# A change to a kernel

A Trainium2 kernel in raw Bass. Each change is traced through the code before it is run; then its result is given, and at the end why.

## The kernel

This version passes the check below. Parts that the changes do not touch are left out, as marked.

~~~python
import concourse.bass as bass
from concourse import mybir
from contextlib import ExitStack
def flamingo_gated_layer(
    nc: bass.Bass,
    x: bass.AP,
    ctx: bass.AP,
    g_xattn: bass.AP,
    g_ffn: bass.AP,
    Wq: bass.AP,
    Wk: bass.AP,
    Wv: bass.AP,
    Wskip: bass.AP,
    c1_w: bass.AP,
    c2_w: bass.AP,
    w1: bass.AP,
    w2t: bass.AP,
    out: bass.AP,
):
# ... lines 20 to 25 left out
    P = 128
    B, C, N = x.shape
    M = ctx.shape[2]
    R = c1_w.shape[0]
    F = w1.shape[0]
    BLK = 32
    TILES = B * C // P
    PAIR = P // C
    ND = N // P
    NF = F // P
    GF = 4
    GROUPS = [(g, min(GF, NF - g)) for g in range(0, NF, GF)]
    NG = len(GROUPS)
# ... lines 39 to 44 stand in the diff
    w1_rows = w1.rearrange("(k p) n -> p k n", p=P)
    w2_rows = w2t.rearrange("(k p) n -> p k n", p=P)
    c2_rows = c2_w.rearrange("(k p) r -> p k r", p=P)
    stack = ExitStack()
    with stack:
        def sb(name, shape, dt=f32):
            return stack.enter_context(nc.sbuf_tensor(name, shape, dt))
        def bank(name):
            return stack.enter_context(nc.psum_tensor(name, [P, 512], f32))
        def sem(name):
            return stack.enter_context(nc.semaphore(name))
        w1T_hi = sb("w1T_hi", [P, ND, F], f32r)
        w1T_lo = sb("w1T_lo", [P, ND, F], f32r)
# ... lines 58 to 65 stand in the diff
        WT_lo = sb("WT_lo", [P, 2, P], f32r)
        ident = sb("ident", [P, P])
# ... lines 68 to 92 stand in the diff
        probs = sb("probs", [P, ND, PAIR, M])
        PT_hi = sb("PT_hi", [P, PAIR, N], f32r)
        PT_lo = sb("PT_lo", [P, PAIR, N], f32r)
        stats2 = sb("stats2", [P, 6])
        mv2 = sb("mv2", [P, 2])
        rstd2 = sb("rstd2", [P, 1])
        xf = sb("xf", [P, N])
        xfT_hi = sb("xfT_hi", [P, ND, P], f32r)
        xfT_lo = sb("xfT_lo", [P, ND, P], f32r)
        t_parts = sb("t_parts", [P, P], f32r)
        blk_max = sb("blk_max", [P, GW // BLK])
        is_max = sb("is_max", [P, GW], bf16)
        first = sb("first", [P, 2, GW], bf16)
        h = sb("h", [P, 2, GW])
# ... lines 107 to 113 stand in the diff
        ffn_ps = bank("ffn")
# ... lines 115 to 124 stand in the diff
        consts_ready = sem("consts_ready")
        tanh_ready = sem("tanh_ready")
        wprod_ready = sem("wprod_ready")
        whi_ready = sem("whi_ready")
        wlo_ready = sem("wlo_ready")
# ... lines 130 to 137 stand in the diff
        c2_top_ready = sem("c2_top_ready")
        c2_parts_ready = sem("c2_parts_ready")
# ... lines 140 to 147 stand in the diff
        up_lo_ready = sem("up_lo_ready")
        ctx_hi_ready = sem("ctx_hi_ready")
        ctx_lo_ready = sem("ctx_lo_ready")
        AV_done = sem("AV_done")
        AV_hi_ready = sem("AV_hi_ready")
        AV_lo_ready = sem("AV_lo_ready")
# ... lines 154 to 161 left out
        xattn_done = sem("xattn_done")
# ... lines 163 to 165 left out
        var1_ready = sem("var1_ready")
# ... lines 167 to 173 left out
        t_hi_ready = sem("t_hi_ready")
        t_ready = sem("t_ready")
# ... lines 176 to 182 left out
        hT_hi_ready = sem("hT_hi_ready")
        hT_lo_ready = sem("hT_lo_ready")
        ffn_done = sem("ffn_done")
        out_ready = sem("out_ready")
# ... lines 187 to 194 stand in the diff
            return buf[:, bass.ds(t, 1), :].rearrange("p o w -> p (o w)")
        def three_passes(ps, lhs_hi, lhs_lo, rhs_hi, rhs_lo, start=True, stop=True):
            nc.tensor.matmul(ps, lhs_hi, rhs_hi, start=start, stop=False)
            nc.tensor.matmul(ps, lhs_hi, rhs_lo, start=False, stop=False)
            return nc.tensor.matmul(ps, lhs_lo, rhs_hi, start=False, stop=stop)
        block = stack.enter_context(nc.Block())
# ... lines 201 to 250 stand in the diff
                pool.wait_ge(var2_ready, t + 1)
                nc.gpsimd.tensor_tensor(rstd2[:], rstd2[:], minus_half[:], ALU.pow).then_inc(rstd2_ready, 1)
            def up_low(t):
                pool.wait_ge(up_hi_ready, t + 1)
                nc.gpsimd.tensor_tensor(up_lo[:], up[:], up_hi[:].bitcast(f32), ALU.subtract).then_inc(up_lo_ready, 1)
            def normalise(t):
                for half in range(2):
                    pool.wait_ge(inv_sum_ready, t * 2 + half + 1)
                    js = slice(half * ND // 2, (half + 1) * ND // 2)
                    cols = slice(half * ND * PAIR // 2, (half + 1) * ND * PAIR // 2)
# ... lines 261 to 306 stand in the diff
                    for jj in range(ND // 2):
                        for b in range(PAIR):
                            j = half * ND // 2 + jj
                            col = j * PAIR + b
                            at = (jj * PAIR + b) * M
                            last = nc.scalar.activation(probs[:, j, b, :], att_ps[half][:, at:at + M], ACT.Exp,
                                                        bias=neg_max[:, col:col + 1],
                                                        accum_out=row_sum[:, col:col + 1])
                    last.then_inc(exp_ready, 1)
            def PT_high(t):
                for b in range(PAIR):
                    act.wait_ge(probs_turned, t * 2 + b + 1)
                    nc.scalar.activation(PT_hi[:, b, :], att_ps[b][:], ACT.Copy).then_inc(PT_hi_ready, 1)
            def xfT_high(t):
                act.wait_ge(xf_turned, t + 1)
# ... lines 322 to 366 stand in the diff
        @block.vector
        def _(dve):
# ... lines 369 to 396 stand in the diff
                    w = ND * PAIR // 2
                    nc.vector.tensor_reduce(neg_max[:, half * w:(half + 1) * w],
                                            att_ps[half][:].rearrange("p (k m) -> p k m", m=M), AX.X, ALU.max,
                                            negate=True).then_inc(neg_max_ready, 1)
            def inv_sums(t):
                for half in range(2):
                    w = ND * PAIR // 2
                    dve.wait_ge(exp_ready, t * 2 + half + 1)
                    nc.vector.reciprocal(inv_sum[:, half * w:(half + 1) * w], row_sum[:, half * w:(half + 1) * w]
                                         ).then_inc(inv_sum_ready, 1)
            def PT_low(t):
                for b in range(PAIR):
                    dve.wait_ge(PT_hi_ready, t * 2 + b + 1)
                    nc.vector.tensor_tensor(PT_lo[:, b, :], att_ps[b][:], PT_hi[:, b, :].bitcast(f32), ALU.subtract
                                            ).then_inc(PT_lo_ready, 1)
            def x2_step(t):
# ... lines 413 to 422 stand in the diff
                dve.wait_ge(rstd2_ready, t + 1)
                nc.vector.tensor_scalar(xf[:], at_tile(rows, t), mv2[:, 0:1], rstd2[:], ALU.subtract, ALU.mult).then_inc(xf_ready, 1)
            def xfT_low(t):
                dve.wait_ge(xfT_hi_ready, t + 1)
# ... lines 427 to 436 stand in the diff
                blocks = inter_ps[g % 2][:, 0:w].rearrange("p (b i) -> p b i", i=BLK)
                nc.vector.tensor_reduce(blk_max[:, 0:w // BLK], blocks, AX.X, ALU.max).then_inc(blk_max_ready, 1)
                dve.wait_ge(blk_max_ready, n + 1)
# ... lines 440 to 445 stand in the diff
            def mask(t, g):
                w = GROUPS[g][1] * P
                n = t * NG + g
                dve.wait_ge(H_done, n + 1)
                dve.wait_ge(first_ready, n + 1)
                nc.vector.scalar_tensor_tensor(h[:, g % 2, 0:w], first[:, g % 2, 0:w], 1.0, H_ps[g % 2][:, 0:w],
                                               ALU.is_equal, ALU.mult).then_inc(h_ready, 1)
            def hT_low(t, g):
                w = GROUPS[g][1] * P
                dve.wait_ge(hT_hi_ready, t * NG + g + 1)
                nc.vector.scalar_tensor_tensor(hT_lo[:, g % 2, 0:w], turn_ps[:, 0:w], 0.0, hT_hi[:, g % 2, 0:w].bitcast(f32),
                                               ALU.max, ALU.subtract).then_inc(hT_lo_ready, 1)
            def result(t):
# ... lines 459 to 524 stand in the diff
            choose(t, 0)
            choose(t, 1)
            for g in range(NG):
                mask(t, g)
                hT_low(t, g)
                if g + 2 < NG:
                    choose(t, g + 2)
            result(t)
        @block.tensor
        def _(pe):
# ... lines 535 to 553 stand in the diff
                for b in range(PAIR):
                    for j in range(ND):
                        last = nc.tensor.transpose(att_ps[b][:, j * P:(j + 1) * P], probs[:, j, b, :], ident[:])
                    last.then_inc(probs_turned, 1)
            def xattn(t):
                pe.wait_ge(PT_lo_ready, t * 2 + 1)
# ... lines 560 to 566 stand in the diff
                pe.wait_ge(xf_ready, t + 1)
                for d in range(ND):
                    last = nc.tensor.transpose(H_ps[0][:, d * P:(d + 1) * P], xf[:, d * P:(d + 1) * P], ident[:])
                last.then_inc(xf_turned, 1)
# ... lines 571 to 579 stand in the diff
                if g == 0:
                    pe.wait_ge(t_ready, t + 1)
                if g >= 2:
                    pe.wait_ge(is_max_ready, t * NG + g - 1)
                nc.tensor.matmul(inter_ps[g % 2][:, 0:n * P], t_parts[:], c2T[:, k0 * P:(k0 + n) * P],
                                 start=True, stop=True).then_inc(inter_done, 1)
            def H(t, g):
                k0, n = GROUPS[g]
                fs = slice(k0 * P, (k0 + n) * P)
                if g >= 2:
                    pe.wait_ge(h_ready, t * NG + g - 1)
                for d in range(ND):
                    last = three_passes(H_ps[g % 2][:, 0:n * P], xfT_hi[:, d, :], xfT_lo[:, d, :], w1T_hi[:, d, fs], w1T_lo[:, d, fs],
                                        d == 0, d == ND - 1)
                last.then_inc(H_done, 1)
            def turn_h(t, g):
                pe.wait_ge(h_ready, t * NG + g + 1)
                if g >= 1:
                    pe.wait_ge(hT_lo_ready, t * NG + g)
                for k in range(GROUPS[g][1]):
                    ks = slice(k * P, (k + 1) * P)
                    last = nc.tensor.transpose(turn_ps[:, ks], h[:, g % 2, ks], ident[:])
                last.then_inc(h_turned, 1)
# ... lines 603 to 631 stand in the diff
                for k in range(n):
                    last = nc.tensor.transpose(inter_ps[g % 2][:, k * P:(k + 1) * P],
# ... lines 634 to 678 stand in the diff
            inter(t, 0)
            inter(t, 1)
            H(t, 0)
            H(t, 1)
            for g in range(NG):
                turn_h(t, g)
                if g + 2 < NG:
                    inter(t, g + 2)
                    H(t, g + 2)
                down(t, g)
_INS = ['x', 'ctx_1024', 'g_xattn', 'g_ffn', 'L0_xattn_Wq', 'L0_xattn_Wk', 'L0_xattn_Wv', 'L0_xattn_Wskip',
# ... lines 690 to 705 left out
~~~

## The check

Each version is built for the chip and then run in the instruction-level simulator with its race detector on. The run must end, and the outputs must be finite and agree with the reference within bounds. A version can fail by a data race, a semaphore race, a deadlock, NaN or inf, wrong values, a read of memory that it has not written, or a refusal by the build. The simulator fills memory that was never written with NaN and refuses most reads of bytes that still belong to an earlier tile.

## Change 1, to the kernel above

~~~diff
--- before.py
+++ after.py
@@ -39,6 +39,8 @@
     GW = GF * P
     EPS = 1e-5
     REP = P // R
+    W1_SLOTS = TILES - 1
+    W2_SLOTS = 4
     x_rows = x.rearrange("(t b) c n -> (b c) t n", b=PAIR)
     out_rows = out.rearrange("(t b) c n -> (b c) t n", b=PAIR)
     ctx_rows = ctx.rearrange("(t b) c m -> (b c) t m", b=PAIR)
@@ -58,8 +60,7 @@
         w2_hi = sb("w2_hi", [P, NF, N], f32r)
         w2_lo = sb("w2_lo", [P, NF, N], f32r)
         c2T = sb("c2T", [P, F], f32r)
-        c1T_hi = sb("c1T_hi", [P, ND * P], f32r)
-        c1T_lo = sb("c1T_lo", [P, ND * P], f32r)
+        c1T_parts = sb("c1T_parts", [P, ND, 2, P // 2], f32r)
         G_hi = sb("G_hi", [P, P], f32r)
         G_lo = sb("G_lo", [P, P], f32r)
         WT_hi = sb("WT_hi", [P, 2, P], f32r)
@@ -68,25 +69,31 @@
         doubling = sb("doubling", [P, GW], bf16)
         minus_half = sb("minus_half", [P, 1])
         eps = sb("eps", [P, 1])
+        over_n = sb("over_n", [P, 1])
+        minus_over_n = sb("minus_over_n", [P, 1])
         gates = sb("gates", [P, 2])
         tanh_g = sb("tanh_g", [P, 2])
+        W_in = sb("W_in", [P, 4, C])
         W_bd = sb("W_bd", [P, 4, P])
         c2_raw = sb("c2_raw", [P, NF, R])
-        c2_top = sb("c2_top", [P, NF, R], f32r)
-        c2_parts = sb("c2_parts", [P, NF + 1, 4, R])
-        w2_stage = sb("w2_stage", [P, 2, N])
+        w2_stage = sb("w2_stage", [P, W2_SLOTS, N])
         rows = sb("rows", [P, TILES, N])
-        stats1 = sb("stats1", [P, 6])
-        mv1 = sb("mv1", [P, 2])
+        x_sum = sb("x_sum", [P, 1])
+        neg_mean = sb("neg_mean", [P, 1])
+        square_sum = sb("square_sum", [P, 1])
+        var_eps = sb("var_eps", [P, 1])
         rstd1 = sb("rstd1", [P, 1])
+        centred = sb("centred", [P, N])
         up = sb("up", [P, N])
         up_hi = sb("up_hi", [P, N], f32r)
         up_lo = sb("up_lo", [P, N], f32r)
         ctx_all = sb("ctx_all", [P, TILES, M])
-        ctx_hi = sb("ctx_hi", [P, PAIR * M], f32r)
-        ctx_lo = sb("ctx_lo", [P, PAIR * M], f32r)
-        AV_hi = sb("AV_hi", [P, 4, P], f32r)
-        AV_lo = sb("AV_lo", [P, 4, P], f32r)
+        ctx_hi = sb("ctx_hi", [P, M], f32r)
+        ctx_lo = sb("ctx_lo", [P, M], f32r)
+        A_hi = sb("A_hi", [P, PAIR * M], f32r)
+        A_lo = sb("A_lo", [P, PAIR * M], f32r)
+        v_hi = sb("v_hi", [P, 2 * PAIR, C], f32r)
+        v_lo = sb("v_lo", [P, 2 * PAIR, C], f32r)
         neg_max = sb("neg_max", [P, ND * PAIR])
         row_sum = sb("row_sum", [P, ND * PAIR])
         inv_sum = sb("inv_sum", [P, ND * PAIR])
@@ -107,7 +114,7 @@
         hT_hi = sb("hT_hi", [P, 2, GW], f32r)
         hT_lo = sb("hT_lo", [P, 2, GW], f32r)
         c1_rep = xf
-        w1_stage = h
+        c2_parts = h[:].rearrange("p a b -> p (a b)")[:, 0:(NF + 1) * 4 * R].rearrange("p (k a r) -> p k a r", a=4, r=R)
         inter_ps = [bank("inter0"), bank("inter1")]
         H_ps = [bank("H0"), bank("H1")]
         turn_ps = bank("turn")
@@ -115,10 +122,12 @@
         att_ps = [bank("att0"), bank("att1")]
         s_x = [sem("x0_in"), sem("xrest_in")]
         s_small = sem("small_in")
-        s_c = sem("c_in")
+        s_c1 = sem("c1_in")
+        s_c2 = sem("c2_in")
+        s_g = sem("gates_in")
         s_ctx = sem("ctx_in")
-        s_w1 = [sem("w1_even_in"), sem("w1_odd_in")]
-        s_w2 = [sem("w2_even_in"), sem("w2_odd_in")]
+        s_w1 = [sem(f"w1_slot{n}_in") for n in range(W1_SLOTS)]
+        s_w2 = [sem(f"w2_slot{n}_in") for n in range(W2_SLOTS)]
         s_out = sem("out_written")
         zeroed = sem("zeroed")
         ident_ready = sem("ident_ready")
@@ -130,8 +139,10 @@
         w1_turned = sem("w1_turned")
         w1_hi_ready = sem("w1_hi_ready")
         w1_lo_ready = sem("w1_lo_ready")
+        W_bd_ready = sem("W_bd_ready")
         w2_hi_ready = sem("w2_hi_ready")
-        w2_lo_ready = sem("w2_lo_ready")
+        w2_lo_even_ready = sem("w2_lo_even_ready")
+        w2_lo_odd_ready = sem("w2_lo_odd_ready")
         c1_turned = sem("c1_turned")
         c1_hi_ready = sem("c1_hi_ready")
         c1_lo_ready = sem("c1_lo_ready")
@@ -140,8 +151,10 @@
         c2_turned = sem("c2_turned")
         c2_ready = sem("c2_ready")
         consts2_ready = sem("consts2_ready")
-        stats1_ready = sem("stats1_ready")
-        mv1_ready = sem("mv1_ready")
+        x_sum_ready = sem("x_sum_ready")
+        neg_mean_ready = sem("neg_mean_ready")
+        centred_ready = sem("centred_ready")
+        square_sum_ready = sem("square_sum_ready")
         rstd1_ready = sem("rstd1_ready")
         up_ready = sem("up_ready")
         up_hi_ready = sem("up_hi_ready")
@@ -187,8 +200,11 @@
         def wait_past(eng, semaphore, n):
             if not isinstance(n, int) or n > 0:
                 eng.wait_ge(semaphore, n)
+        CONSTS = 9
         def flat(buf):
             return buf[:].rearrange("p a b -> p (a b)")
+        def flat2(ap):
+            return ap.rearrange("p a b -> p (a b)")
         def chunks(ps):
             return ps[:].rearrange("p (d f) -> p d f", d=ND)
         def at_tile(buf, t):
@@ -201,50 +217,54 @@
         @block.sync
         def _(sp):
             sp.dma_start(rows[:, 0, :], x_rows[:, 0, :]).then_inc(s_x[0], 16)
-            sp.wait_ge(zeroed, 1)
             for n, w in enumerate((Wk, Wq, Wv, Wskip)):
                 for b in range(PAIR):
-                    sp.dma_start(W_bd[b * C:(b + 1) * C, n, b * C:(b + 1) * C], w).then_inc(s_small, 16)
+                    sp.dma_start(W_in[b * C:(b + 1) * C, n, :], w).then_inc(s_small, 16)
             sp.dma_start(ctx_all[:], ctx_rows).then_inc(s_ctx, 16)
-            def load_w1(k, slot):
-                sp.dma_start(w1_stage[:, slot, :], w1_rows[:, bass.ds(k, 1), :].rearrange("p o n -> p (o n)")
-                             ).then_inc(s_w1[slot], 16)
-            def load_w2(k, slot):
-                sp.dma_start(w2_stage[:, slot, :], w2_rows[:, bass.ds(k, 1), :].rearrange("p o n -> p (o n)")
-                             ).then_inc(s_w2[slot], 16)
-            for slot in range(2):
-                load_w1(slot, slot)
-            for slot in range(2):
-                load_w2(slot, slot)
-            sp.dma_start(rows[:, 1:, :], x_rows[:, 1:, :]).then_inc(s_x[1], 16)
-            with sp.Fori(1, NF // 2) as i:
-                for slot in range(2):
-                    sp.wait_ge(w1_turned, i * 2 + slot - 1)
-                    load_w1(i * 2 + slot, slot)
-                for slot in range(2):
-                    sp.wait_ge(w2_lo_ready, i * 2 + slot - 1)
-                    load_w2(i * 2 + slot, slot)
+            for k in range(NF):
+                slot = k % W1_SLOTS
+                if k >= W1_SLOTS:
+                    sp.wait_ge(w1_turned, k - W1_SLOTS + 1)
+                sp.dma_start(rows[:, 1 + slot, :], w1_rows[:, k, :]).then_inc(s_w1[slot], 16)
+            for k in range(NF):
+                slot = k % W2_SLOTS
+                if k >= W2_SLOTS:
+                    sp.wait_ge(w2_lo_odd_ready if k % 2 else w2_lo_even_ready, (k - W2_SLOTS) // 2 + 1)
+                sp.dma_start(w2_stage[:, slot, :], w2_rows[:, k, :]).then_inc(s_w2[slot], 16)
+                if k == 7:
+                    sp.wait_ge(w1_turned, NF)
+                    sp.dma_start(rows[:, 1, :], x_rows[:, 1, :]).then_inc(s_x[1], 16)
+            sp.dma_start(rows[:, 2:, :], x_rows[:, 2:, :]).then_inc(s_x[1], 16)
             with sp.Fori(0, TILES) as t:
                 sp.wait_ge(out_ready, t + 1)
                 sp.dma_start(out_rows[:, bass.ds(t, 1), :], rows[:, bass.ds(t, 1), :]).then_inc(s_out, 16)
             sp.wait_ge(s_out, 16 * TILES)
         @block.gpsimd
         def _(pool):
-            nc.gpsimd.memset(W_bd[:], 0.0).then_inc(zeroed, 1)
             nc.gpsimd.memset(ident[:], 0.0).then_inc(zeroed, 1)
             nc.gpsimd.memset(minus_half[:], -0.5).then_inc(consts_ready, 1)
             nc.gpsimd.memset(eps[:], EPS).then_inc(consts_ready, 1)
-            nc.gpsimd.memset(ctx_hi[:].bitcast(f32), 0.0).then_inc(consts_ready, 1)
-            nc.gpsimd.memset(ctx_lo[:].bitcast(f32), 0.0).then_inc(consts_ready, 1)
+            nc.gpsimd.memset(over_n[:], 1.0 / N).then_inc(consts_ready, 1)
+            nc.gpsimd.memset(minus_over_n[:], -1.0 / N).then_inc(consts_ready, 1)
             nc.gpsimd.memset(c2_parts[:, NF, :, :], 0.0).then_inc(consts_ready, 1)
-            pool.wait_ge(zeroed, 2)
+            for buf in (A_hi[:], A_lo[:], v_hi[:], v_lo[:]):
+                nc.gpsimd.memset(buf.bitcast(f32), 0.0).then_inc(consts_ready, 1)
+            pool.wait_ge(zeroed, 1)
             nc.gpsimd.affine_select(out=ident[:], in_=ident[:], compare_op=ALU.not_equal, fill=1.0, base=0,
                                     pattern=[[-1, P]], channel_multiplier=1).then_inc(ident_ready, 1)
+            def mean1(t):
+                pool.wait_ge(x_sum_ready, t + 1)
+                nc.gpsimd.tensor_tensor(neg_mean[:], x_sum[:], minus_over_n[:], ALU.mult).then_inc(neg_mean_ready, 1)
             def rstd1_step(t):
-                pool.wait_ge(mv1_ready, t + 1)
-                nc.gpsimd.tensor_tensor(rstd1[:], mv1[:, 1:2], eps[:], ALU.add).then_inc(var1_ready, 1)
-                pool.wait_ge(var1_ready, t + 1)
-                nc.gpsimd.tensor_tensor(rstd1[:], rstd1[:], minus_half[:], ALU.pow).then_inc(rstd1_ready, 1)
+                pool.wait_ge(square_sum_ready, t + 1)
+                nc.gpsimd.tensor_tensor(var_eps[:], square_sum[:], over_n[:], ALU.mult).then_inc(var1_ready, 1)
+                pool.wait_ge(var1_ready, t * 2 + 1)
+                nc.gpsimd.tensor_tensor(var_eps[:], var_eps[:], eps[:], ALU.add).then_inc(var1_ready, 1)
+                pool.wait_ge(var1_ready, t * 2 + 2)
+                nc.gpsimd.tensor_tensor(rstd1[:], var_eps[:], minus_half[:], ALU.pow).then_inc(rstd1_ready, 1)
+            def ctx_low(t):
+                pool.wait_ge(ctx_hi_ready, t + 1)
+                nc.gpsimd.tensor_tensor(ctx_lo[:], at_tile(ctx_all, t), ctx_hi[:].bitcast(f32), ALU.subtract).then_inc(ctx_lo_ready, 1)
             def rstd2_step(t):
                 pool.wait_ge(mv2_ready, t + 1)
                 nc.gpsimd.tensor_tensor(rstd2[:], mv2[:, 1:2], eps[:], ALU.add).then_inc(var2_ready, 1)
@@ -261,46 +281,56 @@
                     pr = probs[:, js, :, :].rearrange("p j b m -> p (j b) m")
                     nc.gpsimd.tensor_tensor(pr, pr, inv_sum[:, cols].unsqueeze(2).to_broadcast([P, ND * PAIR // 2, M]),
                                             ALU.mult).then_inc(probs_ready, 1)
-            pool.wait_ge(consts_ready, 5)
+            def w2_low(k):
+                slot = k % W2_SLOTS
+                pool.wait_ge(w2_hi_ready, k + 1)
+                nc.gpsimd.tensor_tensor(w2_lo[:, k, :], w2_stage[:, slot, :], w2_hi[:, k, :].bitcast(f32),
+                                        ALU.subtract).then_inc(w2_lo_even_ready, 1)
+            pool.wait_ge(consts_ready, CONSTS)
+            mean1(0)
+            ctx_low(0)
             rstd1_step(0)
             up_low(0)
             normalise(0)
+            for k in (0, 2):
+                w2_low(k)
             rstd2_step(0)
-            with pool.Fori(0, NF // 2) as i:
-                for slot in range(2):
-                    k = i * 2 + slot
-                    pool.wait_ge(s_w2[slot], i * 16 + 16)
-                    nc.gpsimd.tensor_copy(at_tile(w2_hi, k), w2_stage[:, slot, :]).then_inc(w2_hi_ready, 1)
-                    pool.wait_ge(w2_hi_ready, k + 1)
-                    nc.gpsimd.tensor_tensor(at_tile(w2_lo, k), w2_stage[:, slot, :], at_tile(w2_hi, k).bitcast(f32),
-                                            ALU.subtract).then_inc(w2_lo_ready, 1)
+            for k in range(4, NF, 2):
+                w2_low(k)
             with pool.Fori(1, TILES) as t:
+                ctx_low(t)
+                mean1(t)
                 rstd1_step(t)
                 up_low(t)
                 normalise(t)
                 rstd2_step(t)
         @block.scalar
         def _(act):
-            act.dma_start(c2_raw[:], c2_rows).then_inc(s_c, 16)
+            act.dma_start(c2_raw[:], c2_rows).then_inc(s_c2, 16)
             for r in range(REP):
-                act.dma_start(c1_rep[r * R:(r + 1) * R, :], c1_w).then_inc(s_c, 16)
-            act.dma_start(gates[:, 0:1], g_xattn.unsqueeze(0).to_broadcast([P, 1])).then_inc(s_c, 16)
-            act.dma_start(gates[:, 1:2], g_ffn.unsqueeze(0).to_broadcast([P, 1])).then_inc(s_c, 16)
-            act.wait_ge(s_c, 16 * (3 + REP))
-            nc.scalar.activation(tanh_g[:], gates[:], ACT.Tanh).then_inc(tanh_ready, 1)
-            def up_high(t):
+                act.dma_start(c1_rep[r * R:(r + 1) * R, :], c1_w).then_inc(s_c1, 16)
+            act.dma_start(gates[:, 0:1], g_xattn.unsqueeze(0).to_broadcast([P, 1])).then_inc(s_g, 16)
+            act.dma_start(gates[:, 1:2], g_ffn.unsqueeze(0).to_broadcast([P, 1])).then_inc(s_g, 16)
+            def norm1(t):
+                nc.scalar.activation(centred[:], at_tile(rows, t), ACT.Copy, accum_out=x_sum[:]).then_inc(x_sum_ready, 1)
+                ctx_high(t)
+                act.wait_ge(neg_mean_ready, t + 1)
+                nc.scalar.activation(centred[:], centred[:], ACT.Identity, bias=neg_mean[:]).then_inc(centred_ready, 1)
+                act.wait_ge(centred_ready, t + 1)
+                nc.scalar.activation(up[:], centred[:], ACT.Square, accum_out=square_sum[:]).then_inc(square_sum_ready, 1)
+                act.wait_ge(rstd1_ready, t + 1)
+                nc.scalar.activation(up[:], centred[:], ACT.Copy, scale=rstd1[:]).then_inc(up_ready, 1)
                 act.wait_ge(up_ready, t + 1)
-                wait_past(act, xattn_done, t)
                 nc.scalar.activation(up_hi[:], up[:], ACT.Copy).then_inc(up_hi_ready, 1)
             def ctx_high(t):
-                wait_past(act, AV_done, t)
-                for b in range(PAIR):
-                    rs, cs = slice(b * C, (b + 1) * C), slice(b * M, (b + 1) * M)
-                    last = nc.scalar.activation(ctx_hi[rs, cs], at_tile(ctx_all, t)[rs, :], ACT.Copy)
-                last.then_inc(ctx_hi_ready, 1)
+                nc.scalar.activation(ctx_hi[:], at_tile(ctx_all, t), ACT.Copy).then_inc(ctx_hi_ready, 1)
             def AV_high(t):
                 act.wait_ge(AV_done, t + 1)
-                nc.scalar.activation(flat(AV_hi), att_ps[0][:], ACT.Copy).then_inc(AV_hi_ready, 1)
+                for b in range(PAIR):
+                    rs = slice(b * C, (b + 1) * C)
+                    nc.scalar.activation(A_hi[rs, b * M:(b + 1) * M], att_ps[0][rs, 0:M], ACT.Copy)
+                nc.scalar.activation(v_hi[:, 0:2 * PAIR:PAIR + 1, :], att_ps[0][:, M:2 * M].rearrange("p (b c) -> p b c", b=PAIR),
+                                     ACT.Copy).then_inc(AV_hi_ready, 1)
             def exps(t):
                 for half in range(2):
                     act.wait_ge(neg_max_ready, t * 2 + half + 1)
@@ -322,45 +352,60 @@
                 nc.scalar.activation(flat(xfT_hi), H_ps[0][:], ACT.Copy).then_inc(xfT_hi_ready, 1)
             def t_high(t):
                 act.wait_ge(t_done, t + 1)
-                nc.scalar.activation(t_parts[0:C, :], inter_ps[0][0:C, 0:P], ACT.Copy).then_inc(t_hi_ready, 1)
+                nc.scalar.activation(t_parts[:], inter_ps[0][:, 0:P], ACT.Copy).then_inc(t_hi_ready, 1)
             def hT_high(t, g):
                 w = GROUPS[g][1] * P
                 act.wait_ge(h_turned, t * NG + g + 1)
                 nc.scalar.activation(hT_hi[:, g % 2, 0:w], turn_ps[:, 0:w], ACT.Relu).then_inc(hT_hi_ready, 1)
+            def w1_high(k0, k1):
+                for k in range(k0, k1):
+                    act.wait_ge(w1_turned, k + 1)
+                    nc.scalar.activation(w1T_hi[:, :, k * P:(k + 1) * P], chunks(H_ps[k % 2]), ACT.Copy).then_inc(w1_hi_ready, 1)
+            def w2_high(k0, k1):
+                for k in range(k0, k1):
+                    slot = k % W2_SLOTS
+                    act.wait_ge(s_w2[slot], 16 * (k // W2_SLOTS + 1))
+                    nc.scalar.activation(w2_hi[:, k, :], w2_stage[:, slot, :], ACT.Copy).then_inc(w2_hi_ready, 1)
+            act.wait_ge(s_x[0], 16)
+            act.wait_ge(s_ctx, 16)
+            norm1(0)
             act.wait_ge(wprod_ready, 1)
             nc.scalar.activation(G_hi[:], H_ps[0][:, 0:P], ACT.Copy, scale=float(C) ** -0.5).then_inc(whi_ready, 1)
             act.wait_ge(wprod_ready, 2)
             nc.scalar.activation(flat(WT_hi), H_ps[1][:, 0:2 * P], ACT.Copy).then_inc(whi_ready, 1)
+            act.wait_ge(consts_ready, CONSTS)
+            AV_high(0)
             act.wait_ge(c1_turned, 1)
-            nc.scalar.activation(c1T_hi[:], turn_ps[:], ACT.Copy).then_inc(c1_hi_ready, 1)
-            act.wait_ge(s_ctx, 16)
-            act.wait_ge(consts_ready, 5)
-            ctx_high(0)
-            up_high(0)
-            AV_high(0)
+            nc.scalar.activation(c1T_parts[:, :, 0, :], chunks(turn_ps)[:, :, 0:P // 2], ACT.Copy).then_inc(c1_hi_ready, 1)
+            act.wait_ge(s_g, 16 * 2)
+            nc.scalar.activation(tanh_g[:], gates[:], ACT.Tanh).then_inc(tanh_ready, 1)
+            w1_high(0, 2)
             exps(0)
+            w1_high(2, 7)
             for g, (k0, n) in enumerate(GROUPS):
                 act.wait_ge(c2_turned, g + 1)
-                nc.scalar.activation(c2T[:, k0 * P:(k0 + n) * P], inter_ps[g % 2][:, 0:n * P], ACT.Copy).then_inc(c2_ready, 1)
+                for half in range(2):
+                    last = nc.scalar.activation(c2T[half * C:(half + 1) * C, k0 * P:(k0 + n) * P], inter_ps[g % 2][0:C, 0:n * P],
+                                                ACT.Copy)
+                last.then_inc(c2_ready, 1)
             PT_high(0)
+            w1_high(7, NF)
+            w2_high(0, 6)
             xfT_high(0)
+            w2_high(6, 10)
             t_high(0)
-            with act.Fori(0, NF // 2) as i:
-                for slot in range(2):
-                    k = i * 2 + slot
-                    act.wait_ge(w1_turned, k + 1)
-                    nc.scalar.activation(w1T_hi[:, :, bass.ds(k * P, P)], chunks(H_ps[slot]), ACT.Copy).then_inc(w1_hi_ready, 1)
+            w2_high(10, NF)
+            act.wait_ge(s_x[1], 32)
             with act.Fori(0, TILES - 1) as t:
-                ctx_high(t + 1)
-                up_high(t + 1)
+                norm1(t + 1)
                 AV_high(t + 1)
                 hT_high(t, 0)
+                hT_high(t, 1)
                 exps(t + 1)
-                hT_high(t, 1)
                 PT_high(t + 1)
                 hT_high(t, 2)
+                hT_high(t, 3)
                 xfT_high(t + 1)
-                hT_high(t, 3)
                 t_high(t + 1)
             for g in range(NG):
                 hT_high(TILES - 1, g)
@@ -369,28 +414,13 @@
             nc.vector.memset(doubling[:], 2.0).then_inc(consts2_ready, 1)
             dve.wait_ge(consts2_ready, 1)
             nc.vector.memset(doubling[:].rearrange("p (b i) -> p b i", i=BLK)[:, :, 0:1], 0.0).then_inc(consts2_ready, 1)
-            nc.vector.memset(t_parts[C:P, :].bitcast(f32), 0.0).then_inc(consts2_ready, 1)
-            def norm1(t):
-                one_more = t + 1 if isinstance(t, int) else nc.vector.to_reg(t + 1)
-                nc.vector.bn_stats(stats1[:], at_tile(rows, t)).then_inc(stats1_ready, 1)
-                dve.wait_ge(consts2_ready, 3)
-                dve.wait_ge(stats1_ready, one_more)
-                nc.vector.bn_aggr(mv1[:], stats1[:]).then_inc(mv1_ready, 1)
-            def up_step(t):
-                dve.wait_ge(rstd1_ready, t + 1)
-                wait_past(dve, up_lo_ready, t)
-                nc.vector.tensor_scalar(up[:], at_tile(rows, t), mv1[:, 0:1], rstd1[:], ALU.subtract, ALU.mult).then_inc(up_ready, 1)
-            def ctx_low(t):
-                dve.wait_ge(ctx_hi_ready, t + 1)
-                wait_past(dve, AV_done, t)
+            def AV_low(t):
+                dve.wait_ge(AV_hi_ready, t + 1)
                 for b in range(PAIR):
                     rs, cs = slice(b * C, (b + 1) * C), slice(b * M, (b + 1) * M)
-                    last = nc.vector.tensor_tensor(ctx_lo[rs, cs], at_tile(ctx_all, t)[rs, :], ctx_hi[rs, cs].bitcast(f32),
-                                                   ALU.subtract)
-                last.then_inc(ctx_lo_ready, 1)
-            def AV_low(t):
-                dve.wait_ge(AV_hi_ready, t + 1)
-                nc.vector.tensor_tensor(flat(AV_lo), att_ps[0][:], flat(AV_hi).bitcast(f32), ALU.subtract).then_inc(AV_lo_ready, 1)
+                    nc.vector.tensor_tensor(A_lo[rs, cs], att_ps[0][rs, 0:M], A_hi[rs, cs].bitcast(f32), ALU.subtract)
+                nc.vector.tensor_tensor(v_lo[:, 0:2 * PAIR:PAIR + 1, :], att_ps[0][:, M:2 * M].rearrange("p (b c) -> p b c", b=PAIR),
+                                        v_hi[:, 0:2 * PAIR:PAIR + 1, :].bitcast(f32), ALU.subtract).then_inc(AV_lo_ready, 1)
             def row_max(t):
                 dve.wait_ge(energy_done, t + 1)
                 for half in range(2):
@@ -413,10 +443,10 @@
                 dve.wait_ge(xattn_done, t + 1)
                 nc.vector.scalar_tensor_tensor(at_tile(rows, t), att_ps[0][:], tanh_g[:, 0:1], at_tile(rows, t),
                                                ALU.mult, ALU.add).then_inc(x2_ready, 1)
-                dve.wait_ge(consts2_ready, 3)
+                dve.wait_ge(consts2_ready, 2)
                 dve.wait_ge(x2_ready, t + 1)
                 nc.vector.bn_stats(stats2[:], at_tile(rows, t)).then_inc(stats2_ready, 1)
-                dve.wait_ge(consts2_ready, 3)
+                dve.wait_ge(consts2_ready, 2)
                 dve.wait_ge(stats2_ready, t + 1)
                 nc.vector.bn_aggr(mv2[:], stats2[:]).then_inc(mv2_ready, 1)
             def xf_step(t):
@@ -427,10 +457,24 @@
                 nc.vector.tensor_tensor(flat(xfT_lo), H_ps[0][:], flat(xfT_hi).bitcast(f32), ALU.subtract).then_inc(xfT_lo_ready, 1)
             def t_low(t):
                 dve.wait_ge(t_hi_ready, t + 1)
-                rs = slice(C // 2, C)
-                nc.vector.tensor_tensor(t_parts[rs, :], inter_ps[0][rs, 0:P], t_parts[rs, :].bitcast(f32), ALU.subtract
-                                        ).then_inc(t_ready, 1)
+                for rs in (slice(P // 4, P // 2), slice(3 * P // 4, P)):
+                    last = nc.vector.tensor_tensor(t_parts[rs, :], inter_ps[0][rs, 0:P], t_parts[rs, :].bitcast(f32), ALU.subtract)
+                last.then_inc(t_ready, 1)
+            def w1_low(k0, k1):
+                for k in range(k0, k1):
+                    ks = slice(k * P, (k + 1) * P)
+                    dve.wait_ge(w1_hi_ready, k + 1)
+                    nc.vector.tensor_tensor(w1T_lo[:, :, ks], chunks(H_ps[k % 2]), w1T_hi[:, :, ks].bitcast(f32), ALU.subtract
+                                            ).then_inc(w1_lo_ready, 1)
+            def w2_low(k0, k1):
+                for k in range(k0, k1, 2):
+                    dve.wait_ge(w2_hi_ready, k + 1)
+                    nc.vector.tensor_tensor(w2_lo[:, k, :], w2_stage[:, k % W2_SLOTS, :], w2_hi[:, k, :].bitcast(f32), ALU.subtract
+                                            ).then_inc(w2_lo_odd_ready, 1)
             def choose(t, g):
+                find_max(t, g)
+                scan(t, g)
+            def find_max(t, g):
                 w = GROUPS[g][1] * P
                 n = t * NG + g
                 dve.wait_ge(inter_done, n + 1)
@@ -440,6 +484,9 @@
                 nc.vector.tensor_tensor(is_max[:, 0:w].rearrange("p (b i) -> p b i", i=BLK), blocks,
                                         blk_max[:, 0:w // BLK].unsqueeze(2).to_broadcast([P, w // BLK, BLK]),
                                         ALU.is_equal).then_inc(is_max_ready, 1)
+            def scan(t, g):
+                w = GROUPS[g][1] * P
+                n = t * NG + g
                 dve.wait_ge(is_max_ready, n + 1)
                 nc.vector.tensor_tensor_scan(first[:, g % 2, 0:w], doubling[:, 0:w], is_max[:, 0:w], 0.0,
                                              ALU.mult, ALU.add).then_inc(first_ready, 1)
@@ -459,66 +506,64 @@
                 dve.wait_ge(ffn_done, t + 1)
                 nc.vector.scalar_tensor_tensor(at_tile(rows, t), ffn_ps[:], tanh_g[:, 1:2], at_tile(rows, t),
                                                ALU.mult, ALU.add).then_inc(out_ready, 1)
-            dve.wait_ge(s_x[0], 16)
-            norm1(0)
-            up_step(0)
-            dve.wait_ge(consts_ready, 5)
-            ctx_low(0)
-            dve.wait_ge(s_c, 16 * (3 + REP))
-            nc.vector.tensor_copy(c2_top[:], c2_raw[:]).then_inc(c2_top_ready, 1)
-            dve.wait_ge(c2_top_ready, 1)
-            for part in range(4):
-                if part % 2 == 0:
-                    nc.vector.tensor_copy(c2_parts[:, 0:NF, part, :], c2_top[:].bitcast(f32)).then_inc(c2_parts_ready, 1)
-                else:
-                    nc.vector.tensor_tensor(c2_parts[:, 0:NF, part, :], c2_raw[:], c2_top[:].bitcast(f32), ALU.subtract
-                                            ).then_inc(c2_parts_ready, 1)
+            nc.vector.memset(W_bd[:], 0.0).then_inc(consts2_ready, 1)
+            dve.wait_ge(consts2_ready, 3)
+            dve.wait_ge(s_small, 16 * 4 * PAIR)
+            for b in range(PAIR):
+                rs = slice(b * C, (b + 1) * C)
+                nc.vector.tensor_copy(W_bd[rs, :, b * C:(b + 1) * C], W_in[rs, :, :]).then_inc(W_bd_ready, 1)
+            dve.wait_ge(s_c2, 16)
+            for part in (0, 2):
+                nc.vector.tensor_copy(c2_parts[:, 0:NF, part, :].bitcast(f32r), c2_raw[:]).then_inc(c2_parts_ready, 1)
+            dve.wait_ge(c2_parts_ready, 1)
+            for part in (1, 3):
+                nc.vector.tensor_tensor(c2_parts[:, 0:NF, part, :], c2_raw[:], c2_parts[:, 0:NF, 0, :], ALU.subtract
+                                        ).then_inc(c2_parts_ready, 1)
             dve.wait_ge(whi_ready, 1)
             nc.vector.scalar_tensor_tensor(G_lo[:], H_ps[0][:, 0:P], float(C) ** -0.5, G_hi[:].bitcast(f32),
                                            ALU.mult, ALU.subtract).then_inc(wlo_ready, 1)
             dve.wait_ge(whi_ready, 2)
             nc.vector.tensor_tensor(flat(WT_lo), H_ps[1][:, 0:2 * P], flat(WT_hi).bitcast(f32), ALU.subtract).then_inc(wlo_ready, 1)
+            dve.wait_ge(consts_ready, CONSTS)
+            AV_low(0)
             dve.wait_ge(c1_hi_ready, 1)
-            nc.vector.tensor_tensor(c1T_lo[:], turn_ps[:], c1T_hi[:].bitcast(f32), ALU.subtract).then_inc(c1_lo_ready, 1)
-            AV_low(0)
+            nc.vector.tensor_tensor(c1T_parts[:, :, 1, :], chunks(turn_ps)[:, :, P // 2:P], c1T_parts[:, :, 0, :].bitcast(f32),
+                                    ALU.subtract).then_inc(c1_lo_ready, 1)
+            w1_low(0, 2)
             row_max(0)
             inv_sums(0)
+            w1_low(2, 7)
             PT_low(0)
             dve.wait_ge(tanh_ready, 1)
+            w1_low(7, NF)
             x2_step(0)
+            w2_low(1, 6)
             xf_step(0)
             xfT_low(0)
+            w2_low(7, 10)
             t_low(0)
-            with dve.Fori(0, NF // 2) as i:
-                for slot in range(2):
-                    k = i * 2 + slot
-                    dve.wait_ge(w1_hi_ready, k + 1)
-                    nc.vector.tensor_tensor(w1T_lo[:, :, bass.ds(k * P, P)], chunks(H_ps[slot]),
-                                            w1T_hi[:, :, bass.ds(k * P, P)].bitcast(f32), ALU.subtract).then_inc(w1_lo_ready, 1)
-            dve.wait_ge(s_x[1], 16)
+            w2_low(11, NF)
             with dve.Fori(0, TILES - 1) as t:
-                norm1(t + 1)
-                ctx_low(t + 1)
                 choose(t, 0)
-                up_step(t + 1)
-                choose(t, 1)
+                mask(t, 0)
+                find_max(t, 1)
                 AV_low(t + 1)
-                mask(t, 0)
+                hT_low(t, 0)
+                scan(t, 1)
                 mask(t, 1)
                 row_max(t + 1)
-                hT_low(t, 0)
+                hT_low(t, 1)
                 choose(t, 2)
                 inv_sums(t + 1)
                 mask(t, 2)
-                hT_low(t, 1)
                 PT_low(t + 1)
                 choose(t, 3)
+                hT_low(t, 2)
+                mask(t, 3)
                 x2_step(t + 1)
-                mask(t, 3)
-                hT_low(t, 2)
                 xf_step(t + 1)
+                hT_low(t, 3)
                 xfT_low(t + 1)
-                hT_low(t, 3)
                 t_low(t + 1)
                 result(t)
             t = TILES - 1
@@ -535,19 +580,15 @@
             def AV(t):
                 pe.wait_ge(ctx_lo_ready, t + 1)
                 wait_past(pe, x2_ready, t)
-                three_passes(att_ps[0][:, 0:PAIR * M], G_hi[:], G_lo[:], ctx_hi[:], ctx_lo[:])
-                for b in range(PAIR):
-                    ms = slice(b * M, (b + 1) * M)
-                    cs = slice((PAIR + b) * P, (PAIR + b + 1) * P)
-                    last = three_passes(att_ps[0][:, cs], ctx_hi[:, ms], ctx_lo[:, ms], WT_hi[:, 0, :], WT_lo[:, 0, :])
-                last.then_inc(AV_done, 1)
+                three_passes(att_ps[0][:, 0:M], G_hi[:], G_lo[:], ctx_hi[:], ctx_lo[:])
+                three_passes(att_ps[0][:, M:2 * M], ctx_hi[:], ctx_lo[:], WT_hi[:, 0, :], WT_lo[:, 0, :]).then_inc(AV_done, 1)
             def energy(t):
                 pe.wait_ge(AV_lo_ready, t + 1)
                 pe.wait_ge(up_lo_ready, t + 1)
                 for j in range(ND):
                     js = slice(j * P, (j + 1) * P)
                     cs = slice(j % 2 * PAIR * M, (j % 2 + 1) * PAIR * M)
-                    last = three_passes(att_ps[j // 2][:, cs], up_hi[:, js], up_lo[:, js], AV_hi[:, 0:PAIR, :], AV_lo[:, 0:PAIR, :])
+                    last = three_passes(att_ps[j // 2][:, cs], up_hi[:, js], up_lo[:, js], A_hi[:], A_lo[:])
                 last.then_inc(energy_done, 1)
             def turn_probs(t):
                 pe.wait_ge(probs_ready, t * 2 + 2)
@@ -560,7 +601,8 @@
                 three_passes(att_ps[0][:], WT_hi[:, 1, :], WT_lo[:, 1, :], up_hi[:], up_lo[:], True, False)
                 for b in range(PAIR):
                     pe.wait_ge(PT_lo_ready, t * 2 + b + 1)
-                    last = three_passes(att_ps[0][:], AV_hi[:, PAIR + b, :], AV_lo[:, PAIR + b, :], PT_hi[:, b, :], PT_lo[:, b, :],
+                    vs = slice(PAIR * b, PAIR * (b + 1))
+                    last = three_passes(att_ps[0][:], flat2(v_hi[:, vs, :]), flat2(v_lo[:, vs, :]), PT_hi[:, b, :], PT_lo[:, b, :],
                                         False, b == PAIR - 1)
                 last.then_inc(xattn_done, 1)
             def turn_xf(t):
@@ -571,9 +613,9 @@
             def low_rank(t):
                 pe.wait_ge(xfT_lo_ready, t + 1)
                 for d in range(ND):
-                    ds = slice(d * P, (d + 1) * P)
-                    last = three_passes(inter_ps[0][:, 0:P], c1T_hi[:, ds], c1T_lo[:, ds], xfT_hi[:, d, :], xfT_lo[:, d, :],
-                                        d == 0, d == ND - 1)
+                    c1 = flat2(c1T_parts[:, d, :, :])
+                    nc.tensor.matmul(inter_ps[0][:, 0:P], c1, xfT_hi[:, d, :], start=d == 0, stop=False)
+                    last = nc.tensor.matmul(inter_ps[0][:, 0:P], c1, xfT_lo[:, d, :], start=False, stop=d == ND - 1)
                 last.then_inc(t_done, 1)
             def inter(t, g):
                 k0, n = GROUPS[g]
@@ -603,29 +645,40 @@
             def down(t, g):
                 k0, n = GROUPS[g]
                 pe.wait_ge(hT_lo_ready, t * NG + g + 1)
-                pe.wait_ge(w2_lo_ready, k0 + n)
+                pe.wait_ge(w2_lo_even_ready, (k0 + n) // 2)
+                pe.wait_ge(w2_lo_odd_ready, (k0 + n) // 2)
                 for k in range(n):
                     ks = slice(k * P, (k + 1) * P)
                     last = three_passes(ffn_ps[:], hT_hi[:, g % 2, ks], hT_lo[:, g % 2, ks], w2_hi[:, k0 + k, :], w2_lo[:, k0 + k, :],
                                         k0 + k == 0, k0 + k == NF - 1)
                 if g == NG - 1:
                     last.then_inc(ffn_done, 1)
+            def turn_w1(k0, k1):
+                for k in range(k0, k1):
+                    slot = k % W1_SLOTS
+                    pe.wait_ge(s_w1[slot], 16 * (k // W1_SLOTS + 1))
+                    if k >= 2:
+                        pe.wait_ge(w1_lo_ready, k - 1)
+                    for d in range(ND):
+                        last = nc.tensor.transpose(H_ps[k % 2][:, d * P:(d + 1) * P], rows[:, 1 + slot, d * P:(d + 1) * P], ident[:])
+                    last.then_inc(w1_turned, 1)
             pe.wait_ge(ident_ready, 1)
-            pe.wait_ge(consts2_ready, 3)
-            pe.wait_ge(s_small, 16 * 4 * PAIR)
+            pe.wait_ge(W_bd_ready, 2)
             nc.tensor.matmul(H_ps[0][:, 0:P], W_bd[:, 0, :], W_bd[:, 1, :], start=True, stop=True).then_inc(wprod_ready, 1)
             for n in range(2):
                 last = nc.tensor.transpose(H_ps[1][:, n * P:(n + 1) * P], W_bd[:, 2 + n, :], ident[:])
             last.then_inc(wprod_ready, 1)
-            pe.wait_ge(s_c, 16 * (3 + REP))
+            pe.wait_ge(wlo_ready, 2)
+            AV(0)
+            pe.wait_ge(s_c1, 16 * REP)
             for d in range(ND):
                 last = nc.tensor.transpose(turn_ps[:, d * P:(d + 1) * P], c1_rep[:, d * P:(d + 1) * P], ident[:])
             last.then_inc(c1_turned, 1)
-            pe.wait_ge(wlo_ready, 2)
-            AV(0)
+            turn_w1(0, 2)
             energy(0)
+            turn_w1(2, 7)
             pe.wait_ge(c2_parts_ready, 4)
-            pe.wait_ge(consts_ready, 5)
+            pe.wait_ge(consts_ready, CONSTS)
             for g, (k0, n) in enumerate(GROUPS):
                 if g >= 2:
                     pe.wait_ge(c2_ready, g - 1)
@@ -634,45 +687,35 @@
                                                c2_parts[:, k0 + k:k0 + k + 2, :, :].rearrange("p k a r -> p (k a r)"), ident[:])
                 last.then_inc(c2_turned, 1)
             turn_probs(0)
+            turn_w1(7, 10)
             xattn(0)
+            turn_w1(10, NF)
+            pe.wait_ge(w1_lo_ready, NF)
             turn_xf(0)
             pe.wait_ge(c1_lo_ready, 1)
             pe.wait_ge(c2_ready, NG)
             low_rank(0)
-            for k in range(2):
-                pe.wait_ge(s_w1[k], 16)
-                for d in range(ND):
-                    last = nc.tensor.transpose(H_ps[k][:, d * P:(d + 1) * P], w1_stage[:, k, d * P:(d + 1) * P], ident[:])
-                last.then_inc(w1_turned, 1)
-            with pe.Fori(1, NF // 2) as i:
-                for slot in range(2):
-                    pe.wait_ge(s_w1[slot], i * 16 + 16)
-                    pe.wait_ge(w1_lo_ready, i * 2 + slot - 1)
-                    for d in range(ND):
-                        last = nc.tensor.transpose(H_ps[slot][:, d * P:(d + 1) * P], w1_stage[:, slot, d * P:(d + 1) * P], ident[:])
-                    last.then_inc(w1_turned, 1)
-            pe.wait_ge(w1_lo_ready, NF)
             with pe.Fori(0, TILES - 1) as t:
                 inter(t, 0)
                 inter(t, 1)
+                H(t, 0)
                 AV(t + 1)
-                H(t, 0)
+                turn_h(t, 0)
                 H(t, 1)
+                inter(t, 2)
                 energy(t + 1)
-                turn_h(t, 0)
-                inter(t, 2)
+                turn_h(t, 1)
+                inter(t, 3)
+                down(t, 0)
                 H(t, 2)
-                down(t, 0)
-                turn_h(t, 1)
                 turn_probs(t + 1)
-                inter(t, 3)
+                turn_h(t, 2)
                 H(t, 3)
                 xattn(t + 1)
                 down(t, 1)
-                turn_h(t, 2)
+                turn_h(t, 3)
+                turn_xf(t + 1)
                 down(t, 2)
-                turn_xf(t + 1)
-                turn_h(t, 3)
                 low_rank(t + 1)
                 down(t, 3)
             t = TILES - 1
~~~

### Trace

1. Diff in order.
 - Constants: W1_SLOTS = TILES-1, W2_SLOTS = 4.
 - Buffers: c1T_parts replaces c1T_hi/lo. New: over_n, minus_over_n, W_in, x_sum, neg_mean, square_sum, var_eps, centred, A_hi/lo, v_hi/lo. w2_stage has 4 slots; ctx_hi/lo shrink to [P,M]; c2_parts moves into h; w1 stages in rows.
 - Semaphores: s_c splits into s_c1/s_c2/s_g; w2_lo splits into even/odd.
 - SP: w1 through rows[1..], then w2, with x rows 2.. last.
 - Pool: mean1, rstd1, ctx_low, even w2_low. ACT: norm1, w1_high, w2_high, AV_high. DVE: W_bd fill, c2 parts, odd w2_low, w1_low, reordered loop. PE: AV, low_rank, turn_w1, reordered loop.

2. Shapes. The setup is left out, so sizes come from use. A bank of 512 split by ND gives N=512, ND=4. `j % 2 * PAIR * M` with two j per bank gives M=128; PAIR=2 gives C=64. Two c2 blocks of 4R columns turned into 128 rows give R=16, REP=8. Explicit groups 0..3 give NG=4, and the old NF//2 pairing needs an even NF, so 14 or 16. Does c2_parts fit h, which has 2*512=1024 floats? It takes (NF+1)*64: 960 for NF=14, 1088 for NF=16. The cuts at 7 (`turn_w1(2, 7)`, `w1_high(7, NF)`) agree with seven w1 slots, so TILES=8 and NF=14. With 16, weights alone take 131072 B and the remaining buffers about 78 KiB before rows, leaving almost nothing for rows of 2048 B per tile; 14 is the consistent reading, though not printed.

3. Space for NF=14, change from before in bytes: c1 -2048, W_in +1024, c2_top -896, c2_parts -3840, w2_stage +4096, centred +2048, ctx -1024, AV to A and v 0, a few small columns. The net is about -640, so it is no larger than the version that built.

4. Pool constants: minus_half, eps, over_n, minus_over_n, c2_parts tail make 5; four zeroed buffers make 9 = CONSTS. `zeroed` now counts ident only, and `wait_ge(zeroed, 1)` agrees. consts2_ready: doubling gives 2, W_bd gives 3; the scan users wait 2. t_parts lost its memset, but t_high now writes all 128 rows.

5. c2_parts in h. DVE writes columns 0..895, Pool the zero block 896..959; PE waits c2_parts_ready 4 and CONSTS. The read k+1=14 meets the zero block. First overwrite is mask(0,0), after H_done, which PE issues later than the c2 transposes, and the Trainium skill's TensorE page has matmuls completing in program order. The lo parts wait for c2_parts_ready 1, from part 0.

6. Low rank algebra. c1T_parts columns 0..63 are hi and 64..127 are lo from other replicas of the same rows, so output rows 0..63 carry hi and 64..127 lo. t_low subtracts on rows 32..63 and 96..127. With c2 parts hi,lo,hi,lo, each half multiplies t_hi and t_lo by c2_hi and c2_lo. c2T copies inter_ps rows 0..63 into both halves, so both sums enter. Sum correct.

7. AV algebra. G and WT are block diagonal, so ctx [P,M] yields A in att_ps[0][:,0:128], rows by b, and v in columns 128..255 as (b c). A_hi receives diagonal blocks. `0:2*PAIR:PAIR+1` names blocks 0 and 3; xattn takes blocks 0:2 = [v0,0] and 2:4 = [0,v1]. The zeros come from the memsets behind CONSTS, awaited by ACT and DVE. The first accumulation group in the bank closes before the second's start clears bits.

8. norm1. centred is written, then changed in place: the wait is neg_mean_ready, which follows x_sum_ready from the first write. Square follows centred_ready; the Copy into up follows rstd1_ready, hence square_sum. var1_ready counts 2t+1, 2t+2. Is `up` overwritten while Pool's up_low(t) reads it, as the old up_lo_ready wait is gone? energy(t) waits up_lo_ready t+1, and exps(t) on ACT follows energy through row_max, before norm1(t+1). up_hi against xattn(t): xfT_high(t) waits xf_turned, which PE issues after xattn(t). ctx_hi against AV(t): AV_high(t) waited AV_done. ctx_low on Pool sits behind ctx_hi_ready, so those orders carry across.

9. w1 ring. Loads 0..6 go free to rows 1..7; load 7 waits w1_turned 1, load 13 waits 7. turn_w1(0,2) overwrites H_ps after wlo_ready 2. k=2 waits w1_lo_ready 1; k=9 waits 8, which is w1_low(7) after PT_low(0); PT_low needs only PT_high, whose probs_turned PE issued before k=7. No cycle. x row 1 waits w1_turned 14 in SP, and x rows 2.. follow that wait in SP order. ACT waits s_x[1] 32, the full count of both DMAs. DVE dropped its x waits, but x2_step follows xattn_done, downstream of ACT's waits.

10. w2 ring. Load 4 waits even 1 (k=0, Pool); 5 waits odd 1 (k=1, DVE after x2_step(0)). ACT w2_high(0,6) therefore needs xattn(0), which needs PT_lo, with PT_high earlier on ACT; w1_low(7,NF) is fed by w1_high(7,NF), also earlier. DVE w2_low(5) needs hi count 6, which is available. Then xf_step: Pool does k=0,2 before rstd2_step, so no circle. Load 8 waits even 3 (k=4, Pool, after rstd2). Load 9 waits odd 3 (k=5). Load 11 waits odd 4 (k=7), 13 waits odd 5 (k=9, before t_low). t_high comes after w2_high(6,10). All run. Down waits 2,4,6,7 per parity; seven of each exist.

11. Steady loop, t=0. DVE: choose0, mask0, find_max1, AV_low(1), hT_low0. PE: inter0, inter1, H0, AV(1), turn_h0. ACT: norm1(1), AV_high, hT_high0. AV needs Pool's ctx_low(1), first in Pool's loop. Then mask1 needs H1; row_max needs energy, after inter2 (is_max 1). hT_low1 precedes choose2, with hT_high1 before exps. PT_low needs turn_probs, after H2 (h_ready 1). hT_low2, mask3 (H3 after turn_h2), x2, xf, hT_low3 (turn_h3 before turn_xf), xfT_low, t_low, result. Every wait has an earlier producer.

12. Reuse in that loop. hT slot 0 for g=2: down0 precedes turn_h2 on PE. Slot 1 for g=3: down1 precedes turn_h3. is_max for find_max1: mask0 waited first_ready. turn_xf over H_ps[0]: turn_h2 waited for mask2. inter(t+1,1): find_max(t,3) precedes xfT_low, which low_rank awaited. ffn_ps in the next down0: hT_low follows result(t) on DVE. inter_ps[0] for low_rank: choose2 is earlier than xfT_low. No open pair is left.

13. Legality. Pool touches only SBUF. DVE has one PSUM input per instruction. c2T crosses from partitions 0..63 to 64..127 on ACT, with quadrant starts; Copy takes a [P,1] scale and Identity the bias, and the page allows pointer scale.

14. Forecast: no fault was found. The riskiest change is staging w1 in rows, closed by `sp.wait_ge(w1_turned, NF)` with ACT's `wait_ge(s_x[1], 32)`; residual doubt lies in the unprinted NF and in builder rules for the ACT forms.

Verdict before the run: it passes the check (chance of passing: 80 in 100).

### Result

The version passed the check.

## Why change 1 passed

A near version failed with a data race:

~~~text
RaceCondition: Single-core race (core 0)
WRITE(W_bd) without proper synchronization with prior op WRITE(W_bd) which is Pool instruction #5, but this WRITE is only synchronized with Pool instructions through #4.
Prior Instruction I-134 :  PL Memset out=[dt.float32@W_bd_set:[[512, 128], [1, 512]]] mode=Const constant=0  update:S[zeroed]++1
Current Instruction I-442 : DVE Memset out=[dt.float32@W_bd_set:[[512, 128], [1, 512]]] mode=Const constant=0  update:S[consts2_ready]++1
~~~

From that version to this one (the hunks that bear on the fault; 6 others are left out):

~~~diff
--- before.py
+++ after.py
@@ -240,5 +242,4 @@
         @block.gpsimd
         def _(pool):
-            nc.gpsimd.memset(W_bd[:], 0.0).then_inc(zeroed, 1)
             nc.gpsimd.memset(ident[:], 0.0).then_inc(zeroed, 1)
             nc.gpsimd.memset(minus_half[:], -0.5).then_inc(consts_ready, 1)
@@ -249,5 +250,5 @@
             for buf in (A_hi[:], A_lo[:], v_hi[:], v_lo[:]):
                 nc.gpsimd.memset(buf.bitcast(f32), 0.0).then_inc(consts_ready, 1)
-            pool.wait_ge(zeroed, 2)
+            pool.wait_ge(zeroed, 1)
             nc.gpsimd.affine_select(out=ident[:], in_=ident[:], compare_op=ALU.not_equal, fill=1.0, base=0,
                                     pattern=[[-1, P]], channel_multiplier=1).then_inc(ident_ready, 1)
~~~

The easiest break is the move of W_bd's zero fill. In the starting kernel Pool cleared W_bd and SP held `sp.wait_ge(zeroed, 1)` before its DMAs wrote the blocks there. The change drops that wait, lands the weights in W_in, and lets DVE clear and fill W_bd.

Three lines keep it right: `nc.vector.memset(W_bd[:], 0.0).then_inc(consts2_ready, 1)`, `dve.wait_ge(consts2_ready, 3)` before the two `tensor_copy` fills, and `pe.wait_ge(W_bd_ready, 2)` before the matmul. The count 3 needs both doubling memsets and this one, and W_bd has no other writer.

The near version still had `nc.gpsimd.memset(W_bd[:], 0.0).then_inc(zeroed, 1)` and `pool.wait_ge(zeroed, 2)`. In the lines shown only Pool waits on `zeroed`, and no DVE wait names it. The message names exactly that pair: Pool memset I-134 and DVE memset I-442, ordered with Pool only through #4, while the first write is Pool #5.

The deciding rule comes from the message, and the Trainium skill's overview agrees: engines run independently and synchronise only through semaphores. Both memsets write zero, but the Pool one is equally unordered with the DVE fills, so on a chip late zeros could erase weights (not run).

The trace in hindsight. The forecast was right. One clause is false: step 4 says the scan users wait 2, but the waits `dve.wait_ge(consts2_ready, 2)` stand in `x2_step`, before `bn_stats` and `bn_aggr`. `scan` has no wait on `consts2_ready`; its read of `doubling` is covered by DVE's earlier `dve.wait_ge(consts2_ready, 3)`, so the outcome is not affected. The outcome was reached by tracing the rings, the loop and the buffer reuse in steps 5 to 12.

The place where the near version broke got little attention. Step 4 recounts "`zeroed` now counts ident only" and "W_bd gives 3", both true, but never asks who else clears W_bd or which wait orders that write.

Step 2 rested on left-out shapes. Its NF=14 follows from the printed slice: (NF+1)*64 must fit 1024, and an even NF with four groups is 14 or 16. The -640 bytes of step 3 recount correctly. The pass settles, for the simulator and the build, the doubt over NF and over the ACT forms.

To carry over. When a buffer's clear moves from one engine to another, check that the old engine's clear is gone and its semaphore counts are lowered, and that the new clear is waited on before the fills.
